# Perceiver-style stack: attentions, quantised MLP, context cross-attention, mixture of experts

A Trainium2 kernel in raw Bass, and a series of changes to it. Each change is traced through the code, then its result is given.

The activations stay in SBUF as `x_all`, and each layer runs as an `nc.Block` in which the engines are ordered by counted semaphores. The changes concern `context_attention`, which handles 32 contexts `n`, two per row tile `t`, and walks 13 key tiles `kt` for each. PE makes scores in `st`, the scalar engine writes exponentials into four `prob` slots (a ring of three plus one for the last tile), and PE adds the values into `av`. Pool sums the `p = 0` half into `acc[0]` and the vector engine the `p = 1` half into `acc[1]`; PE turns both sums into denominators in the PSUM tensor `misc`. The vector engine inverts them into `rden`, scales `summed` into `heads`, and adds the output product, which also lands in `misc`, to `x_all`.

## The inputs

The reference program's inputs, by name, type and shape:

~~~text
x: float32 [32, 64, 256]
ctx_512: float32 [32, 1601, 64]
L0_xattn_Wq: float32 [256, 256]
L0_xattn_Wkv_expand: float32 [512, 64]
L0_xattn_Wout: float32 [256, 256]
L0_attn_Wq: float32 [256, 256]
L0_attn_bq: float32 [256]
L0_attn_Wk: float32 [256, 256]
L0_attn_bk: float32 [256]
L0_attn_Wv: float32 [256, 256]
L0_attn_bv: float32 [256]
L0_attn_Wo: float32 [256, 256]
L0_attn_bo: float32 [256]
L0_ffn_w1: float32 [1024, 256]
L0_ffn_w2: float32 [256, 1024]
L1_xattn_Wq: float32 [2048, 256]
L1_xattn_w_kc_q: float32 [16, 128, 192]
L1_xattn_w_kc_kv: float32 [16, 128, 64]
L1_xattn_W_qr: float32 [16, 192, 64]
L1_xattn_W_kr: float32 [16, 64, 64]
L1_xattn_Wo: float32 [256, 2048]
L1_attn_Wq: float32 [256, 256]
L1_attn_Wk: float32 [256, 256]
L1_attn_Wv: float32 [256, 256]
L1_attn_Wo: float32 [256, 256]
L1_ffn_gate_w: float32 [16, 256]
L1_ffn_sgate_w: float32 [1, 256]
L1_ffn_w13: float32 [16, 352, 256]
L1_ffn_w2: float32 [16, 256, 176]
L1_ffn_shared_gate_up_w: float32 [1408, 256]
L1_ffn_shared_down_w: float32 [256, 704]
~~~

## The kernel

This version passes the check below. Parts that the changes do not touch are left out, as marked.

~~~python
import math
from contextlib import ExitStack
import numpy as np
import concourse.bass as bass
from concourse import mybir
F32 = mybir.dt.float32
F32R = mybir.dt.float32r
BF16 = mybir.dt.bfloat16
ALU = mybir.AluOpType
ACT = mybir.ActivationFunctionType
AX = mybir.AxisListType
P = 128
B, S, D = 32, 64, 256
NT = B * S // P
DC = D // P
H, DH = 16, 16
NP = H // 2
SLOTS = 2
ROUNDS = NT // SLOTS
EPS = 1e-5
SK = 1601
DCX = 64
FF = 1024
ROUND = 1.5 * 2.0 ** 23
LOWEST = -(2.0 - 2.0 ** -7) * 2.0 ** 127
LEAD = 1
class Steps:
    def __init__(self, engine, sem):
        self.engine, self.sem, self.base, self.n = engine, sem, 0, 0
    def start(self, base):
        self.base, self.n = base, 0
    def each(self, make):
        for g in range(SLOTS):
            last = make(g)
        self.done(last)
    def done(self, instruction):
        instruction.then_inc(self.sem, 1)
        self.n += 1
        self.engine.wait_ge(self.sem, self.base + self.n)
# ... lines 40 to 53 left out
def small_attention(nc, sb, pb, sem, kind, name, w, x_all, const, nth, steps_before):
    ident, identb, maskb, head4, onesbd = (const[k] for k in ("ident", "identb", "maskb", "head4", "onesbd"))
    G = range(SLOTS)
# ... lines 57 to 111 left out
    def is_first(r):
        return isinstance(r, int) and r == 0
    with nc.Block() as block:
        @block.gpsimd
        def _(pool):
# ... lines 117 to 120 left out
            with pool.Fori(0, ROUNDS) as r:
# ... lines 122 to 131 left out
                if kind == "bias":
                    for g in G:
                        x = x_all[:, bass.ds(r * SLOTS + g, 1), :]
                        pool.wait_ge(s_xn, r * SLOTS + before + g + 1)
                        pool.tensor_tensor(x, x, added[:, :].unsqueeze(1), ALU.add).then_inc(s_xb, 1)
        @block.tensor
        def _(pe):
# ... lines 139 to 141 left out
            def turn_x(r, g):
                pe.wait_ge(s_xn, r * SLOTS + before + g + 1)
                for c in range(DC):
                    last = pe.transpose(front[g][:, c * P:(c + 1) * P], xn[g][:, c * P:(c + 1) * P], ident[:, :])
                last.then_inc(s_xT, 1)
# ... lines 147 to 182 left out
            def scores(r, g):
                pe.wait_ge(s_x, LEAD + r * SLOTS + before)
                pe.wait_ge(s_qTc, r * SLOTS + before + g + 1)
                pe.wait_ge(s_kbd, r * SLOTS + before + g + 1)
# ... lines 187 to 197 left out
            def turn_probs(r, g):
                pe.wait_ge(s_exp, r * SLOTS + before + g + 1)
                for j in range(NP):
                    last = pe.transpose(score[g][:, j // 4, (j % 4) * P:(j % 4 + 1) * P],
# ... lines 202 to 216 left out
            def out(r, g):
                pe.wait_ge(s_on, r * SLOTS + before + g + 1)
                for c in range(DC):
                    last = pe.matmul(score[g][:, 1, 0:D], headsT[g][:, c, :], w["o"][:, c, :],
                                     start=(c == 0), stop=(c == DC - 1))
                last.then_inc(s_y, 1)
# ... lines 223 to 232 left out
        def _(act):
            def keep_xT(r, g):
                act.wait_ge(s_xT, r * SLOTS + before + g + 1)
                act.copy(xnT[g][:, :, :], front[g][:, 0:D]).then_inc(s_xTc, 1)
            def keep_qk(r, g):
                if kind == "context":
                    act.wait_ge(s_qk, LEAD + r * SLOTS + before + g + 1)
                    act.copy(qk[g][:, :], front[g][:, :]).then_inc(s_qkc, 1)
# ... lines 241 to 257 left out
            def exps(r, g):
                act.wait_ge(s_shift, r * SLOTS + before + g + 1)
                act.activation(prob[g][:, :, :], prob[g][:, :, :], ACT.Exp, scale=DH ** -0.5).then_inc(s_exp, 1)
            def keep_probT(r, g):
                act.wait_ge(s_pT, r * SLOTS + before + g + 1)
                act.copy(probT[g][:, 0:4, :], score[g][:, 0, :])
                act.copy(probT[g][:, 4:8, :], score[g][:, 1, :]).then_inc(s_pTc, 1)
# ... lines 265 to 267 left out
        def _(dve):
# ... lines 269 to 271 left out
            if kind == "bias":
                dve.wait_ge(s_bo, 1)
                dve.tensor_tensor(added[:, :], front[0][:, 0:D], w["bo"][:, :], ALU.add).then_inc(s_boc, 1)
            def normalise(r, slot):
                if slot:
                    return
# ... lines 278 to 281 left out
                for g in G:
                    dve.tensor_scalar(mv[g][:, 1:2], mv[g][:, 1:2], EPS, None, ALU.add).then_inc(s_var, 1)
                for g in G:
                    dve.wait_ge(s_rstd, r * SLOTS + before + g + 1)
                    dve.tensor_scalar(xn[g][:, :], x[g], mv[g][:, 0:1], rstd[g][:, 0:1], ALU.subtract, ALU.mult)\
                        .then_inc(s_xn, 1)
            def keep_qk(r, g):
# ... lines 289 to 291 left out
                if kind == "bias":
                    dve.tensor_tensor(qk[g][:, :], front[g][:, :], w["bqk"][:, :], ALU.add).then_inc(s_qkc, 1)
                else:
                    t2p = t2[g][:, :].rearrange("p (n e) -> p n e", e=2)
# ... lines 296 to 299 left out
                    step.done(dve.tensor_tensor(t2p[:, :, 1], fp[:, :, 0], sn[:, :, 1], ALU.mult))
                    dve.tensor_tensor(qk[g][:, :], t1[g][:, :], t2[g][:, :], ALU.add).then_inc(s_qkc, 1)
            def shift(r, g):
                dve.wait_ge(s_sc, r * SLOTS + before + g + 1)
# ... lines 304 to 307 left out
            def scale_heads(r, g):
                dve.wait_ge(s_o, r * SLOTS + before + g + 1)
                step.done(dve.reciprocal(rden[g][:, :], score[g][:, 0, D:2 * D]))
                dve.tensor_tensor(headsT[g][:, :, :], score[g][:, 0, 0:D].rearrange("p (c t) -> p c t", c=DC),
                                  rden[g][:, :].rearrange("p (c t) -> p c t", c=DC), ALU.mult).then_inc(s_on, 1)
            def update_x(r, g):
                dve.wait_ge(s_y, r * SLOTS + before + g + 1)
                if kind == "bias":
                    dve.wait_ge(s_xb, r * SLOTS + g + 1)
                x = x_all[:, bass.ds(r * SLOTS + g, 1), :]
                dve.tensor_tensor(x, score[g][:, 1, 0:D].unsqueeze(1), x, ALU.add).then_inc(s_x, 1)
            def start(r):
                step.start(r * dve_steps + steps_before + steps_ahead)
# ... lines 321 to 324 left out
CH, CK, CQ = 16, 128, 192
HALF = CQ // 2
CP = CH // 2
QW = CP * S
SKP = 1608
KQ = SKP // 4
KC = 402
NKC = SKP // KC
NKT = -(-SK // P)
NSUM = NKT - 1
PIECES = 16
# ... lines 336 to 342 left out
def absorb_weights(nc, sem, raw, wbig, mw, wvo):
    wq, wkcq, wqrT, wkrT, wkckv, woT = (raw[key] for key in ("wq", "wkcq", "wqrT", "wkrT", "wkckv", "woT"))
    with ExitStack() as prep:
        bank = [prep.enter_context(nc.psum_tensor(f"cx_prep{i}", [P, 512], F32)) for i in range(8)]
# ... lines 347 to 349 left out
        def big(pe, o, n):
            j, c = divmod(n, DC)
            for e in range(2):
                last = pe.matmul(o[:, e * CQ:(e + 1) * CQ], wq[:, 2 * j + e, c * P:(c + 1) * P],
                                 wkcq[:, 2 * j + e, :], start=True, stop=True)
            return last
# ... lines 356 to 363 left out
        def values(pe, o, j):
            for e in range(2):
                last = pe.matmul(o[DCX * e:DCX * e + DCX, 0:D], wkckv[:, 2 * j + e, :], woT[:, 2 * j + e, :],
                                 start=True, stop=True)
            return last
# ... lines 369 to 371 left out
        with nc.Block() as block:
            @block.tensor
            def _(pe):
                for n, (product, j, _, _) in enumerate(jobs):
                    if n >= 8:
                        pe.wait_ge(s_act if n % 2 else s_dve, (n - 8) // 2 + 1)
                    product(pe, bank[n % 8], j).then_inc(s_made, 1)
            @block.vector
            def _(dve):
                for n, (_, _, kept, w) in enumerate(jobs):
                    if n % 2 == 0:
                        dve.wait_ge(s_made, n + 1)
                        dve.tensor_copy(kept, bank[n % 8][:, 0:w]).then_inc(s_dve, 1)
            @block.scalar
            def _(act):
                for n, (_, _, kept, w) in enumerate(jobs):
                    if n % 2 == 1:
                        act.wait_ge(s_made, n + 1)
                        act.copy(kept, bank[n % 8][:, 0:w]).then_inc(s_act, 1)
def context_attention(nc, sb, pb, sem, a, x_all, const, wbig, mw, wvo):
# ... lines 392 to 394 left out
    ksin = sb("cx_ksin", [DCX, SKP])
    ctx = sb("cx_ctx", [DCX, SKP])
    ctxr = sb("cx_ctxr", [DCX, SKP])
    kr = sb("cx_kr", [DCX, SKP])
    k1 = [sb(f"cx_k1{i}", [P, SKP], F32R) for i in range(2)]
    k2 = [sb(f"cx_k2{i}", [P, SKP], F32R) for i in range(2)]
    kv = [sb(f"cx_kv{i}", [P, NKT, DCX]) for i in range(2)]
    q1 = [sb(f"cx_q1{i}", [P, 2, CP, S], F32R) for i in range(2)]
    q2 = [sb(f"cx_q2{i}", [P, 2, CP, S], F32R) for i in range(2)]
    qs = sb("cx_qs", [DCX, 2, CP, S])
    stats = sb("cx_stats", [P, 6])
    mv = sb("cx_mv", [P, 3])
    rstd = sb("cx_rstd", [P, 1])
    xn = sb("cx_xn", [P, D])
    xnT = sb("cx_xnT", [P, DC, P])
    turn = [sb(f"cx_turn{i}", [P, 2, 3, 2, S]) for i in range(2)]
    RING = 3
    prob = [sb(f"cx_prob{i}", [P, 2, QW]) for i in range(RING + 1)]
    acc = [sb(f"cx_acc{e}", [P, QW]) for e in range(2)]
    ones = sb("cx_ones", [P, DCX])
    identb = sb("cx_identb", [P, P], BF16)
    mhalf = sb("cx_mhalf", [P, PIECES // 2, 2])
    nmax = sb("cx_nmax", [P, PIECES // 2])
    nmh = sb("cx_nmh", [P, PIECES // 2], BF16)
    nml = sb("cx_nml", [P, PIECES // 2], BF16)
    rden = sb("cx_rden", [P, QW])
    summed = sb("cx_summed", [P, CP, S])
    heads = sb("cx_heads", [P, CP, 2, S])
    mx = [pb(f"cx_mx{i}", [P, 2, 512]) for i in range(2)]
    st = [pb(f"cx_st{e}", [P, 512]) for e in range(2)]
    av = pb("cx_av", [P, 512])
    misc = pb("cx_misc", [P, 512])
    load(nc, sem("cx_loaded"), [(tab[:, :, :, :], a["cx_tab"]), (kcos[:, :], a["cx_kcos"]),
                                (ksin[:, :], a["cx_ksin"])])
    s_set = sem("cx_padding_set")
    s_one = sem("cx_ones_set")
    s_ctx = sem("cx_context_loaded")
    s_rope = sem("cx_context_turned")
    s_kr = sem("cx_keys_summed")
    s_k1 = sem("cx_kh_kept")
    s_k2 = sem("cx_k2_kept")
    s_kl = sem("cx_kl_kept")
    s_kt = sem("cx_keys_transposed")
    s_kv = sem("cx_kv_kept")
    s_var = sem("cx_variance")
    s_rstd = sem("cx_rstd_made")
    s_xn = sem("cx_normalised")
    s_xT = sem("cx_x_turned")
    s_xTc = sem("cx_xT_kept")
    s_big = sem("cx_big_queries")
    s_rot = sem("cx_queries_rotated")
    s_eff = sem("cx_queries_made")
    s_q1a = sem("cx_even_q1_kept")
    s_q2a = sem("cx_even_q2_kept")
    s_q1b = sem("cx_odd_q1_kept")
    s_q2b = sem("cx_odd_q2_kept")
    s_mx = sem("cx_max_scores")
    s_mr = sem("cx_max_reduced")
    s_nm = sem("cx_negated_max")
    s_row = sem("cx_max_row")
    s_rowk = sem("cx_max_row_kept")
    s_st = sem("cx_scores")
    s_exp = sem("cx_exp")
    s_av = sem("cx_values_added")
    s_acc = [sem("cx_even_sum"), sem("cx_odd_sum")]
    s_sum = sem("cx_denominators")
    s_rcp = sem("cx_reciprocals")
    s_avk = sem("cx_summed_kept")
    s_hd = sem("cx_heads_scaled")
    s_out = sem("cx_out")
    s_x = sem("cx_x_updated")
    s_dve = sem("cx_dve_step")
    def nk(kt):
        return min(P, SK - kt * P)
    HEADS_AT = 2
    OUT_AT = 4
    TURN_AT = 6
    ROWS_AT = NKT - 3
    SUM_AT = (8, 9, 11, 12)
    def pieces(e, kt, third):
        start, end = 3 * (5 if e else 3), 3 * ROWS_AT
        first = lambda k: min(max(0, -(-(k - start) * PIECES // (end - start))), PIECES)
        return range(first(3 * kt + third), first(3 * kt + third + 1))
    def slot(kt):
        return kt % RING if kt < NKT - 1 else RING
    def batches(engine, before, batch):
        before()
        batch(0, 0, 0, True, True)
        with engine.Fori(0, NT - 2) as t:
            batch(2 * t + 1, t, 1, True, True)
# ... lines 485 to 488 left out
    def is_first(n):
        return isinstance(n, int) and n == 0
    with nc.Block() as block:
        @block.sync
        def _(sp):
            def fetch(n):
                sp.dma_start(ctx[:, :], a["cx_ctxT"][bass.ds(n, 1), :, :]).then_inc(s_ctx, 16)
                sp.dma_start(ctxr[:, :], a["cx_ctxrT"][bass.ds(n, 1), :, :]).then_inc(s_ctx, 16)
            fetch(0)
            with sp.Fori(1, B) as n:
                sp.wait_ge(s_kr, n * NKC)
                fetch(n)
        @block.gpsimd
        def _(pool):
            def rotate(n, c):
                cols = slice(c * KC, (c + 1) * KC)
                if c == 0:
                    pool.wait_ge(s_ctx, 32 * n + 32)
                pool.tensor_tensor(ctx[:, cols], ctx[:, cols], kcos[:, cols], ALU.mult)
                pool.tensor_tensor(ctxr[:, cols], ctxr[:, cols], ksin[:, cols], ALU.mult).then_inc(s_rope, 1)
            def root(t):
                pool.wait_ge(s_var, t + 1)
                pool.tensor_tensor(rstd[:, :], mv[:, 1:2], const["minus_half"][:, 0:1], ALU.pow).then_inc(s_rstd, 1)
            def add(n, kt):
                rows = slice(0, nk(kt))
                pool.wait_ge(s_exp, n * 2 * NKT + 2 * kt + 1)
                if kt == 1:
                    pool.wait_ge(s_sum, n)
                else:
                    pool.wait_ge(s_acc[0], n * NSUM + kt - 1)
                sofar = prob[0][rows, 0, :] if kt == 1 else acc[0][rows, :]
                pool.tensor_tensor(acc[0][rows, :], sofar, prob[slot(kt)][rows, 0, :], ALU.add)\
                    .then_inc(s_acc[0], 1)
            def before():
                for i in range(2):
                    pool.memset(k2[i][DCX:P, :].bitcast(F32), 0.0).then_inc(s_set, 1)
                    pool.memset(q2[i][DCX:P, :, :, :].bitcast(F32), 0.0).then_inc(s_set, 1)
                pool.wait_ge(s_set, 4)
                for i in range(2):
                    pool.memset(k2[i][DCX:DCX + 1, :].bitcast(F32), 1.0).then_inc(s_set, 1)
                pool.wait_ge(s_set, 6)
                root(0)
                for n in range(2):
                    for c in range(NKC):
                        rotate(n, c)
            def batch(n, t, e, more, next):
                for kt in range(1, NKT):
                    add(n, kt)
                    if more and kt % 2 == 1 and 3 <= kt < 3 + 2 * NKC:
                        rotate(n + 2, kt // 2 - 1)
                    if more and e == 0 and kt == ROWS_AT:
# ... lines 540 to 542 left out
        def _(pe):
# ... lines 544 to 584 left out
            def queries(t, j):
                if 2 <= j < CP + 2:
                    effective(t, j - 2)
                if j < CP:
                    big(t, j)
            def max_scores(t, n, e, i):
# ... lines 591 to 600 left out
                if not (is_first(n) and i < 2):
                    pe.wait_ge(s_mr, n * PIECES + max(i - 1, 0))
                q = q1[e][:, :, :, :].rearrange("p e j s -> p (e j s)")[:, (i // 2) * P:(i // 2 + 1) * P]
                for h in range(2):
# ... lines 605 to 607 left out
            def max_rows(n, p):
# ... lines 609 to 613 left out
                for i in range(4):
                    for part, (w, lo) in enumerate(((nmh, True), (nml, False))):
                        last = pe.matmul(misc[0:1, i * P:(i + 1) * P], w[:, 4 * p + i:4 * p + i + 1], identb[:, :],
                                         start=(part == 0), stop=(part == 1))
                last.then_inc(s_row, 1)
            def scores(n, e, kt, p):
                keys = slice(kt * P, kt * P + nk(kt))
                g = 2 * kt + p
                if not (is_first(n) and g < 2):
                    pe.wait_ge(s_exp, n * 2 * NKT + g - 1)
                if g == 0:
                    pe.wait_ge(s_rowk, 2 * n + 2)
                pe.matmul(st[p][0:nk(kt), :], k1[e][:, keys], q1[e][:, p, :, :], start=True, stop=False)
                pe.matmul(st[p][0:nk(kt), :], k2[e][:, keys], q2[e][:, p, :, :], start=False, stop=True)\
                    .then_inc(s_st, 1)
            def values(n, e, kt):
                pe.wait_ge(s_exp, n * 2 * NKT + 2 * kt + 2)
                if kt == 0:
                    pe.wait_ge(s_kv, 2 * n + 2)
                    if not is_first(n):
                        pe.wait_ge(s_avk, n)
                for p in range(2):
                    last = pe.matmul(av[DCX * p:DCX * p + DCX, :], kv[e][0:nk(kt), kt, :],
                                     prob[slot(kt)][0:nk(kt), p, :], start=(kt == 0), stop=(kt == NKT - 1))
                last.then_inc(s_av, 1)
            def denominators(n):
                for p in range(2):
                    pe.wait_ge(s_acc[p], (n + 1) * NSUM)
                pe.wait_ge(s_rowk, min(2 * n + 4, 2 * B) if isinstance(n, int) else 2 * n + 4)
                for p in range(2):
                    last = pe.matmul(misc[DCX * p:DCX * p + DCX, :], ones[:, :], acc[p][:, :], start=True, stop=True)
                last.then_inc(s_sum, 1)
            def out(t):
                pe.wait_ge(s_hd, 2 * t + 2)
                for j in range(CP):
                    last = pe.matmul(misc[:, 0:D], heads[:, j, :, :], wvo[:, j, :],
                                     start=(j == 0), stop=(j == CP - 1))
                last.then_inc(s_out, 1)
            def before():
                pe.wait_ge(s_set, 6)
                pe.wait_ge(s_one, 1)
                turn_keys(0, 0)
                turn_keys(0, 1)
                turn_x(0)
                for j in range(CP + 2):
                    queries(0, j)
                for i in range(PIECES):
                    max_scores(0, 0, 0, i)
                max_rows(0, 0)
                max_rows(0, 1)
                scores(0, 0, 0, 0)
                scores(0, 0, 0, 1)
            def batch(n, t, e, more, next):
                for kt in range(NKT):
                    if kt == 0 and more and e == 1:
                        turn_x(t + 1)
# ... lines 670 to 685 left out
                    if kt in (TURN_AT, TURN_AT + 1) and next:
                        if kt == TURN_AT and not is_first(n):
                            if e == 0:
                                pe.wait_ge(s_x, t)
                            else:
                                pe.wait_ge(s_hd, n)
                        turn_keys(n + 1, kt - TURN_AT)
                    if kt in (ROWS_AT, ROWS_AT + 1) and next:
# ... lines 694 to 698 left out
        def _(act):
            def keep_keys(n, e, k, s_k):
                act.wait_ge(s_kr, (n + 1) * NKC)
                if not isinstance(n, int) or n >= 2:
                    act.wait_ge(s_st, (n - 1) * 2 * NKT)
                act.copy(k[e][0:DCX, :], kr[:, :]).then_inc(s_k, 1)
            def keep_kv(n, e, q):
                act.wait_ge(s_kt, 2 * n + q + 1)
                if q == 0:
                    if not isinstance(n, int) or n >= 2:
                        act.wait_ge(s_av, (n - 1) * NKT)
                    act.copy(kv[e][:, 0:8, :], misc[:, :]).then_inc(s_kv, 1)
                else:
                    m = nk(NKT - 1)
                    act.copy(kv[e][:, 8:NKT - 1, :], misc[:, 0:(NKT - 9) * DCX])
                    act.copy(kv[e][0:m, NKT - 1, :], misc[0:m, (NKT - 9) * DCX:(NKT - 8) * DCX]).then_inc(s_kv, 1)
            def keep_x(t):
                act.wait_ge(s_xT, t + 1)
                act.copy(xnT[:, :, :], mx[0][:, 0, 0:D]).then_inc(s_xTc, 1)
            def keep_queries(t, g):
                act.wait_ge(s_eff, t * CP + 4 * g + 4)
                if g == 0 and not is_first(t):
                    act.wait_ge(s_st, (2 * t - 1) * 2 * NKT)
                    act.wait_ge(s_q2b, t)
                for e in range(2):
# ... lines 724 to 728 left out
            def odd_queries(t):
                if not is_first(t):
                    act.wait_ge(s_st, 2 * t * 2 * NKT)
                for up in range(2):
                    last = act.copy(q1[1][DCX * up:DCX * up + DCX, :, :, :], qs[:, :, :, :])
                last.then_inc(s_q1b, 1)
            def exps(n, kt):
                rows = slice(0, nk(kt))
                for p in range(2):
                    act.wait_ge(s_st, n * 2 * NKT + 2 * kt + p + 1)
                    if p == 0 and not (is_first(n) and (kt < RING or kt == NKT - 1)):
                        if kt == NKT - 1:
                            use, m = n - 1, NKT - 1
                        elif kt < RING:
                            use, m = n - 1, NKT - 1 - RING + kt
                        else:
                            use, m = n, kt - RING
                        act.wait_ge(s_av, use * NKT + m + 1)
                        for s in s_acc:
                            act.wait_ge(s, use * NSUM + max(m, 1))
                    act.activation(prob[slot(kt)][rows, p, :], st[p][rows, :], ACT.Exp).then_inc(s_exp, 1)
            def keep_rows(n, e, p):
                act.wait_ge(s_row, 2 * n + p + 1)
                act.copy(q2[e][DCX:DCX + 1, p, :, :], misc[0:1, :]).then_inc(s_rowk, 1)
            def keep_summed(n):
                act.wait_ge(s_av, (n + 1) * NKT)
                if not is_first(n):
                    act.wait_ge(s_hd, n)
                act.copy(summed[:, :, :], av[:, :]).then_inc(s_avk, 1)
            def before():
                act.wait_ge(s_set, 6)
                keep_keys(0, 0, k1, s_k1)
                keep_keys(0, 0, k2, s_k2)
                keep_kv(0, 0, 0)
                keep_kv(0, 0, 1)
                keep_x(0)
                for g in range(2):
                    keep_queries(0, g)
                keep_rows(0, 0, 0)
                keep_rows(0, 0, 1)
            def batch(n, t, e, more, next):
                for kt in range(NKT):
                    exps(n, kt)
                    if kt == 0 and not is_first(n):
# ... lines 773 to 790 left out
        def _(dve):
            step = Steps(dve, s_dve)
            def sum_keys(n, c):
                cols = slice(c * KC, (c + 1) * KC)
                dve.wait_ge(s_rope, n * NKC + c + 1)
                if c == 0 and not is_first(n):
                    dve.wait_ge(s_k2, n)
                    dve.wait_ge(s_kt, 2 * n)
                    dve.wait_ge(s_kl, n)
                dve.tensor_tensor(kr[:, cols], ctx[:, cols], ctxr[:, cols], ALU.add).then_inc(s_kr, 1)
            def keep_kl(n, e):
                dve.wait_ge(s_k1, n + 1)
                dve.wait_ge(s_kr, (n + 1) * NKC)
                dve.tensor_tensor(k1[e][DCX:P, :], kr[:, :], k1[e][0:DCX, :].bitcast(F32), ALU.subtract)\
                    .then_inc(s_kl, 1)
            def normalise(t, base):
# ... lines 807 to 810 left out
                step.done(dve.bn_aggr(mv[:, 0:2], stats[:, :]))
                dve.tensor_scalar(mv[:, 1:2], mv[:, 1:2], EPS, None, ALU.add).then_inc(s_var, 1)
                dve.wait_ge(s_rstd, t + 1)
                if not is_first(t):
                    dve.wait_ge(s_xT, t)
                dve.tensor_scalar(xn[:, :], x, mv[:, 0:1], rstd[:, 0:1], ALU.subtract, ALU.mult).then_inc(s_xn, 1)
            def rotate(t, j):
                dve.wait_ge(s_big, t * CP + j + 1)
                if j >= 2:
                    dve.wait_ge(s_eff, t * CP + j - 1)
                q = mx[j % 2][:, 0, 0:3 * P].rearrange("p (m b s) -> p m b s", b=2, s=S)
                for cs in range(2):
                    last = dve.tensor_tensor(turn[j % 2][:, cs, :, :, :], q,
                                             tab[:, cs, :, :].unsqueeze(2).broadcast_to([P, 3, 2, S]), ALU.mult)
                last.then_inc(s_rot, 1)
# ... lines 826 to 828 left out
                    q = mx[g][DCX * e:DCX * e + DCX, 1, :].rearrange("p (j b s) -> p j b s", b=2, s=S)
                    last = dve.tensor_tensor(q2[0][0:DCX, e, 4 * g:4 * g + 4, :], q[:, :, 0, :],
                                             q1[0][0:DCX, e, 4 * g:4 * g + 4, :].bitcast(F32), ALU.subtract)
                last.then_inc(s_q2a, 1)
            def odd_queries(t):
                dve.wait_ge(s_q1b, t + 1)
                dve.tensor_tensor(q2[1][0:DCX, :, :, :], qs[:, :, :, :], q1[1][0:DCX, :, :, :].bitcast(F32),
                                  ALU.subtract).then_inc(s_q2b, 1)
            def reduce_max(n, i):
                dve.wait_ge(s_mx, n * PIECES + i + 1)
                dve.tensor_reduce(mhalf[:, i // 2, i % 2:i % 2 + 1], mx[i % 2][:, :, 0:KQ], AX.XY, ALU.max)\
                    .then_inc(s_mr, 1)
            def negate_max(n, base):
                step.start(base)
                dve.wait_ge(s_mr, (n + 1) * PIECES)
                step.done(dve.tensor_reduce(nmax[:, :], mhalf[:, :, :], AX.X, ALU.max, negate=True))
                step.done(dve.tensor_copy(nmh[:, :], nmax[:, :]))
                dve.tensor_tensor(nml[:, :], nmax[:, :], nmh[:, :], ALU.subtract).then_inc(s_nm, 1)
            def add(n, kt):
                rows = slice(0, nk(kt))
                dve.wait_ge(s_exp, n * 2 * NKT + 2 * kt + 2)
                if kt == 1:
                    dve.wait_ge(s_sum, n)
                else:
                    dve.wait_ge(s_acc[1], n * NSUM + kt - 1)
                sofar = prob[0][rows, 1, :] if kt == 1 else acc[1][rows, :]
                dve.tensor_tensor(acc[1][rows, :], sofar, prob[slot(kt)][rows, 1, :], ALU.add)\
                    .then_inc(s_acc[1], 1)
            def invert(n, half):
                dve.wait_ge(s_sum, n + 1)
                cols = slice(half * QW // 2, (half + 1) * QW // 2)
                dve.reciprocal(rden[:, cols], misc[:, cols]).then_inc(s_rcp, 1)
            def scale_heads(n, e):
                dve.wait_ge(s_rcp, 2 * n + 2)
                dve.wait_ge(s_avk, n + 1)
                dve.tensor_tensor(heads[:, :, e, :], summed[:, :, :], rden[:, :].rearrange("p (j s) -> p j s", s=S),
                                  ALU.mult).then_inc(s_hd, 1)
            def update_x(t):
                dve.wait_ge(s_out, t + 1)
                x = x_all[:, bass.ds(t, 1), :]
                dve.tensor_tensor(x, misc[:, 0:D].unsqueeze(1), x, ALU.add).then_inc(s_x, 1)
            def before():
                dve.memset(ones[:, :], 1.0)
                dve.tensor_copy(identb[:, :], ident[:, :]).then_inc(s_one, 1)
                normalise(0, 0)
                for c in range(NKC):
                    sum_keys(0, c)
                keep_kl(0, 0)
                for j in range(CP):
                    rotate(0, j)
                    if j == 5:
                        split(0, 0)
                split(0, 1)
                for c in range(NKC):
                    sum_keys(1, c)
                for i in range(PIECES):
                    reduce_max(0, i)
                negate_max(0, 2)
            def batch(n, t, e, more, next):
                base = 4 + 6 * t + (4 if e else 0)
                for kt in range(NKT):
                    for third in range(3):
                        if third == 1 and kt:
                            add(n, kt)
                        if third < 2 and more and e == 1 and kt < CP // 2:
                            rotate(t + 1, 2 * kt + third)
                        if next:
                            for i in pieces(e, kt, third):
                                reduce_max(n + 1, i)
                    if kt == 0 and e == 0:
                        odd_queries(t)
                    if kt == 1 and next:
                        keep_kl(n + 1, 1 - e)
                    if kt in (HEADS_AT, HEADS_AT + 1) and not is_first(n):
                        invert(n - 1, kt - HEADS_AT)
                        if kt == HEADS_AT + 1:
                            scale_heads(n - 1, 1 - e)
                    if kt in (3, 4) and more and e == 1:
                        split(t + 1, kt - 3)
                    if kt == OUT_AT + 1 and e == 0 and not is_first(n):
                        update_x(t - 1)
                    if more and kt in SUM_AT:
                        sum_keys(n + 2, SUM_AT.index(kt))
                    if more and e == 0 and kt == ROWS_AT:
                        normalise(t + 1, base + (2 if next else 0))
                    if next and kt == ROWS_AT - 1:
                        negate_max(n + 1, base)
# ... lines 916 to 919 left out
            update_x(NT - 1)
def context_layout(inp, a, rows, spread):
    f = np.float32
    a["cx_wq"] = inp["L1_xattn_Wq"].reshape(CH, CK, D).transpose(1, 0, 2)
# ... lines 924 to 931 left out
    def angles(n, dim):
        inv = f(1.0) / f(10000.0) ** (np.arange(0, dim, 2, dtype=f) / f(dim))
        g = np.arange(n, dtype=f)[:, None] * inv[None, :].astype(f)
        return np.repeat(np.cos(g), 2, axis=1).astype(f), np.repeat(np.sin(g), 2, axis=1).astype(f)
# ... lines 936 to 946 left out
    a["cx_ctxrT"] = np.roll(ctxT, DCX // 2, axis=1)
def quantise_rows(dve, step, rows, q_out, amax, inv, back, tmp, signal):
    step.each(lambda g: dve.tensor_reduce(amax[g], rows[g], AX.X, ALU.max, apply_absolute_value=True))
    step.each(lambda g: dve.tensor_scalar(amax[g], amax[g], 1e-5, None, ALU.max))
# ... lines 951 to 956 left out
    for g in range(SLOTS):
        dve.tensor_scalar(q_out[g], tmp[g], -128.0, None, ALU.max).then_inc(signal, 1)
def quantised_mlp(nc, sb, pb, sem, a, x_all, const, sem_later, later):
    ident = const["ident"]
    name = "f0"
    G = range(SLOTS)
    FC = FF // P
# ... lines 964 to 968 left out
    with ExitStack() as prep:
        def psb(nm, shape, dt=F32):
            return prep.enter_context(nc.sbuf_tensor(nm, shape, dt))
        def ppb(nm, shape, dt=F32):
            return prep.enter_context(nc.psum_tensor(nm, shape, dt))
# ... lines 974 to 1056 left out
    with nc.Block() as block:
# ... lines 1058 to 1065 left out
        def _(pe):
            def turn_y1(r, g):
                pe.wait_ge(s_y1, r * SLOTS + g + 1)
                for c in range(DC):
                    last = pe.transpose(turned[g][:, c, :], y1[g][:, c * P:(c + 1) * P], identb[:, :])
                last.then_inc(s_y1T, 1)
# ... lines 1072 to 1080 left out
            def turn_y2(r, g):
                pe.wait_ge(s_y2, r * SLOTS + g + 1)
                for i in range(FC):
                    last = pe.transpose(turned[g][:, i, :], y2[g][:, i * P:(i + 1) * P], identb[:, :])
                last.then_inc(s_y2T, 1)
            def down_product(r, g):
                pe.wait_ge(s_y2Tc, r * SLOTS + g + 1)
                if not (isinstance(r, int) and r == 0):
                    pe.wait_ge(s_x, r * SLOTS)
                for i in range(FC):
                    last = pe.matmul(front[g][:, 0:D], y2T[g][:, i, :], w2T[:, i, :], start=(i == 0), stop=(i == FC - 1))
# ... lines 1092 to 1095 left out
            def keep_y1T(r, g):
                act.wait_ge(s_y1T, r * SLOTS + g + 1)
                act.copy(y1T[g][:, :, :], turned[g][:, 0:DC, :]).then_inc(s_y1Tc, 1)
            def gelu(r, g):
                act.wait_ge(s_hid, r * SLOTS + g + 1)
                act.activation(hid[g][:, :], hid[g][:, :], ACT.Gelu_apprx_tanh).then_inc(s_gelu, 1)
            def keep_y2T(r, g):
                act.wait_ge(s_y2T, r * SLOTS + g + 1)
                act.copy(y2T[g][:, :, :], turned[g][:, :, :]).then_inc(s_y2Tc, 1)
            rounds(act, (keep_y1T, gelu), ((keep_y1T, 1), (keep_y2T, 0), (gelu, 1)))
        @block.vector
        def _(dve):
            step = Steps(dve, s_dve)
            def normalise(r, slot):
                if slot:
                    return
# ... lines 1112 to 1115 left out
                for g in G:
                    dve.tensor_scalar(mv[g][:, 1:2], mv[g][:, 1:2], EPS, None, ALU.add).then_inc(s_var, 1)
                dve.wait_ge(s_rstd, r * SLOTS + SLOTS)
                step.each(lambda g: dve.tensor_scalar(xn[g][:, :], x[g], mv[g][:, 0:1], rstd[g][:, 0:1],
# ... lines 1120 to 1123 left out
            def hidden(r, g):
                dve.wait_ge(s_up, r * SLOTS + g + 1)
                dve.scalar_tensor_tensor(out=hid[g][:, :], in0=up[g][:, :], scalar=back[g][:, 0:1], in1=s1row[:, :],
                                         op0=ALU.mult, op1=ALU.mult).then_inc(s_hid, 1)
            def quantise_hidden(r, slot):
                if slot:
                    return
# ... lines 1131 to 1134 left out
            def update_x(r, g):
                if g:
                    return
                dve.wait_ge(s_down, r * SLOTS + SLOTS)
                step.each(lambda g: dve.scalar_tensor_tensor(
                    out=tmp[g][:, 0:D], in0=front[g][:, 0:D], scalar=back[g][:, 1:2], in1=s2row[:, :],
                    op0=ALU.mult, op1=ALU.mult))
                for g in G:
                    x = x_all[:, bass.ds(r * SLOTS + g, 1), :]
                    dve.tensor_tensor(x, tmp[g][:, 0:D].unsqueeze(1), x, ALU.add).then_inc(s_x, 1)
            step.start(0)
            rounds(dve, (normalise, hidden), ((normalise, 1), (quantise_hidden, 0), (hidden, 1), (update_x, 0)),
                   lambda r: step.start(r * dve_steps + steps_ahead))
E, TOPK, FE = 16, 4, 176
NE = 20
NF = NE * FE
NFC = -(-NF // P)
# ... lines 1152 to 1160 left out
def experts_mlp(nc, sb, pb, sem, x_all, const, wgu, wd, wr, before):
    ident = const["ident"]
    G = range(SLOTS)
# ... lines 1164 to 1176 left out
    RING = 3
# ... lines 1178 to 1184 left out
    NQ = NFC // 4
    LAST = [min(-(-(512 * (q + 1)) // FE), NE) - 1 for q in range(NQ)]
    TURN = {min(LAST[q] + 2, NE): q for q in range(NQ)}
# ... lines 1188 to 1204 left out
    FRONT_STEPS = 9
    def rounds(engine, tile):
        with engine.Fori(0, ROUNDS - 1) as r:
            for g in G:
                tile(r * SLOTS + g, g, True)
        for g in G:
            tile((ROUNDS - 1) * SLOTS + g, g, g + 1 < SLOTS)
    with nc.Block() as block:
        @block.gpsimd
        def _(pool):
            def root(t, g):
                pool.wait_ge(s_var, t + 1)
                pool.tensor_tensor(rstd[g][:, :], mv[g][:, 1:2], const["minus_half"][:, 0:1], ALU.pow)\
                    .then_inc(s_rstd, 1)
            def tile(t, g, follows):
                if follows:
                    root(t + 1, 1 - g)
# ... lines 1222 to 1224 left out
        def _(pe):
            pe.sem_inc(s_turn, LEAD)
            def turn_x(t, g):
                pe.wait_ge(s_xn, t + 1)
                for c in range(DC):
                    last = pe.transpose(front[:, c * P:(c + 1) * P], xn[g][:, c * P:(c + 1) * P], ident[:, :])
                last.then_inc(s_xT, 1)
# ... lines 1232 to 1257 left out
            def down(t, q):
                pe.wait_ge(s_turnc, LEAD + t * NQ + q + 1)
                if q == 0:
                    pe.wait_ge(s_x, LEAD + t)
                for k in range(4 * q, 4 * q + 4):
                    n = min(P, NF - k * P)
                    last = pe.matmul(acc[:, 0:D], hidT[q % 2][0:n, k % 4, :], wd[0:n, k, :],
                                     start=(k == 0), stop=(k == NFC - 1))
                if q == NQ - 1:
                    last.then_inc(s_acc, 1)
            def tile(t, g, follows):
                for e in range(NE):
# ... lines 1270 to 1287 left out
            def keep_xT(t, g):
                act.wait_ge(s_xT, t + 1)
                act.copy(xnT[g][:, :, :], front[:, 0:D]).then_inc(s_xTc, 1)
            def router_exp(t, g):
                act.wait_ge(s_lg, t + 1)
                act.activation(rw[g][:, 0:E], logit[g][:, 0:E], ACT.Exp, bias=nmax[g][:, 0:1],
                               accum_out=rsum[g][:, 0:1])
                act.activation(rw[g][:, E:E + 1], logit[g][:, E:E + 1], ACT.Exp, scale=-1.0).then_inc(s_rx, 1)
            def silus(t, e):
                act.wait_ge(s_gu, t * NE + e + 1)
                act.activation(silu[e % RING][:, :], gu[e % RING][:, 0:FE], ACT.Silu).then_inc(s_silu, 1)
# ... lines 1299 to 1320 left out
        def _(dve):
# ... lines 1322 to 1324 left out
            def normalise(t, g):
# ... lines 1326 to 1328 left out
                step.done(dve.bn_aggr(mv[g][:, 0:2], stats[g][:, :]))
                dve.tensor_scalar(mv[g][:, 1:2], mv[g][:, 1:2], EPS, None, ALU.add).then_inc(s_var, 1)
                dve.wait_ge(s_rstd, t + 1)
                dve.tensor_scalar(xn[g][:, :], x, mv[g][:, 0:1], rstd[g][:, 0:1], ALU.subtract, ALU.mult)\
                    .then_inc(s_xn, 1)
            def logits(t, g):
                dve.wait_ge(s_rl, t + 1)
                step.done(dve.tensor_copy(logit[g][:, :], front[:, 0:E + 1]))
                dve.tensor_reduce(nmax[g][:, :], logit[g][:, 0:E], AX.X, ALU.max, negate=True).then_inc(s_lg, 1)
            def coefficients(t, g):
                dve.wait_ge(s_rx, t + 1)
# ... lines 1340 to 1361 left out
            def update_x(t):
                dve.wait_ge(s_acc, t + 1)
                x = x_all[:, bass.ds(t, 1), :]
                dve.tensor_tensor(x, acc[:, 0:D].unsqueeze(1), x, ALU.add).then_inc(s_x, 1)
            def tile(t, g, follows):
                for e in range(NE):
# ... lines 1368 to 1379 left out
            rounds(dve, tile)
def more_layout(inp, a, rows, spread):
    context_layout(inp, a, rows, spread)
    f = np.float32
# ... lines 1384 to 1397 left out
        def _(sp):
            for dst, src in pairs[0::2]:
                sp.dma_start(dst, src).then_inc(sem_loaded, 16)
            for dst, src in later:
                sp.dma_start(dst, src).then_inc(sem_later, 16)
            sp.wait_ge(sem_loaded, 16 * len(pairs))
        @block.scalar
        def _(act):
            for dst, src in pairs[1::2]:
                act.dma_start(dst, src).then_inc(sem_loaded, 16)
def await_load(nc, sem_loaded, pairs):
    with nc.Block() as block:
        @block.sync
        def _(sp):
            sp.wait_ge(sem_loaded, 16 * len(pairs))
# ... lines 1413 to 1424 left out
def perceiver(nc, a, out):
    with ExitStack() as whole:
        semaphores = {}
        def sem(name):
            if name not in semaphores:
                semaphores[name] = whole.enter_context(nc.semaphore(name))
            return semaphores[name]
        def holder(stack):
            def sb(name, shape, dt=F32):
                return stack.enter_context(nc.sbuf_tensor(name, shape, dt))
            def pb(name, shape, dt=F32):
                return stack.enter_context(nc.psum_tensor(name, shape, dt))
# ... lines 1437 to 1452 left out
            def _(dve):
                dve.tensor_copy(const["identb"][:, :], const["ident"][:, :])
                dve.tensor_copy(const["maskb"][:, :], const["mask"][:, :]).then_inc(sem("s_const_cast"), 1)
# ... lines 1456 to 1488 left out
            def _(sp):
                sp.dma_start(out.rearrange("(t p) d -> p t d", p=P), x_all[:, :, :]).then_inc(s_out, 16)
                sp.wait_ge(s_out, 16)
GROUPS = (("a0", None), ("a1", None), ("f0", "cx"), ("a2", "moe"))
def _layout(inp):
    f = np.float32
    def rows(m):
        n, k = m.shape
        return m.T.reshape(k // P, P, n).transpose(1, 0, 2)
    def spread(v):
        return np.broadcast_to(v, (P,) + v.shape)
    def halves(m):
        u, c, i, e = np.meshgrid(np.arange(2), np.arange(2), np.arange(2), np.arange(2), indexing="ij")
        head = (8 * c + 4 * u + 2 * i + e).reshape(NP, 2).T
        columns = head[:, :, None] * DH + np.arange(DH)
        return m[..., columns].reshape(m.shape[:-1] + (2, P))
# ... lines 1505 to 1526 left out
    a["a2_cos"] = np.tile(np.repeat(cos, 2, axis=1), (1, 2 * H))
    a["a2_sin"] = np.tile(np.stack([-sin, sin], axis=2).reshape(P, DH), (1, 2 * H))
    more_layout(inp, a, rows, spread)
    return {k: np.ascontiguousarray(v) for k, v in a.items()}
def kernel(**inputs):
# ... lines 1532 to 1535 left out
    aps = {k: nc.dram_tensor(f"in_{k}", v.shape, mybir.dt.from_np(v.dtype), kind="ExternalInput").ap()
           for k, v in arrays.items()}
    out = nc.dram_tensor("out_x", (B * S, D), F32, kind="ExternalOutput").ap()
# ... lines 1539 to 1542 left out
~~~

## The check

Each version is built for the chip and then run in the instruction-level simulator with its race detector on. The run must end, and the outputs must be finite and agree with the reference within bounds. A version can fail by a data race (a PSUM bank conflict among them), a semaphore race, a deadlock, NaN or inf, wrong values, a read of memory that it has not written, or a refusal by the build. The simulator fills memory that was never written with NaN and refuses most reads of bytes that still belong to an earlier tile.

## Change 1, to the kernel above

~~~diff
--- before.py
+++ after.py
@@ -857,7 +857,7 @@
             def invert(n, half):
                 dve.wait_ge(s_sum, n + 1)
                 cols = slice(half * QW // 2, (half + 1) * QW // 2)
-                dve.reciprocal(rden[:, cols], misc[:, cols]).then_inc(s_rcp, 1)
+                dve.reciprocal(misc[:, cols], misc[:, cols]).then_inc(s_rcp, 1)
             def scale_heads(n, e):
                 dve.wait_ge(s_rcp, 2 * n + 2)
                 dve.wait_ge(s_avk, n + 1)
~~~

The change makes `invert` write its reciprocals into `misc`, over the denominators that it reads, in place of `rden`. Two things are to be checked: whether no other engine touches `misc` between the matmuls of `denominators` and the end of both halves of `invert`, and whether `rden` holds the reciprocals when `scale_heads` reads it.

The two halves of `invert` take columns 0 to 255 and 256 to 511 of `misc`, and each writes exactly the columns it reads. Both wait for `s_sum` at n + 1, the increment on the last matmul of `denominators`. `scale_heads` still waits for `s_rcp` at 2n + 2 before it counts `s_hd`. PE waits for `s_hd` or the later `s_x` before `turn_keys`, and `out` waits for `s_hd`. `denominators(31)` waits for `s_acc[1]` at 384, whose last increment comes from `add(31, 12)`, queued on the vector engine behind that `s_rcp` wait for n = 30. The first place holds.

`rden` is allocated by `sb("cx_rden", [P, QW])`, and its writer was the changed line in `invert`. The reciprocals now go to `misc`, but `scale_heads` still passes `rden[:, :].rearrange("p (j s) -> p j s", s=S)`.

In batch n = 1 at kt = 3, `scale_heads(0, 0)` finds `s_rcp` at 2 and reads 512 columns of `rden` that received nothing. The count is met while the tensor was never written, so the version reads memory that it has not written.

Verdict: it reads memory that it has not written, or goes out of bounds.

Result: the version read memory that it had not written, or went out of bounds.

~~~text
RuntimeError: Attempt to read data for sbuf tensor cx_rden (id: 168) accessed memory that's potentially conflicting with
  - f0_y21 (line 1434, 
~~~

## Change 2, to the kernel above

~~~diff
--- before.py
+++ after.py
@@ -410,14 +410,13 @@
     turn = [sb(f"cx_turn{i}", [P, 2, 3, 2, S]) for i in range(2)]
     RING = 3
     prob = [sb(f"cx_prob{i}", [P, 2, QW]) for i in range(RING + 1)]
-    acc = [sb(f"cx_acc{e}", [P, QW]) for e in range(2)]
+    acc = sb("cx_acc", [P, 2, QW])
     ones = sb("cx_ones", [P, DCX])
     identb = sb("cx_identb", [P, P], BF16)
     mhalf = sb("cx_mhalf", [P, PIECES // 2, 2])
     nmax = sb("cx_nmax", [P, PIECES // 2])
     nmh = sb("cx_nmh", [P, PIECES // 2], BF16)
     nml = sb("cx_nml", [P, PIECES // 2], BF16)
-    rden = sb("cx_rden", [P, QW])
     summed = sb("cx_summed", [P, CP, S])
     heads = sb("cx_heads", [P, CP, 2, S])
     mx = [pb(f"cx_mx{i}", [P, 2, 512]) for i in range(2)]
@@ -456,7 +455,7 @@
     s_st = sem("cx_scores")
     s_exp = sem("cx_exp")
     s_av = sem("cx_values_added")
-    s_acc = [sem("cx_even_sum"), sem("cx_odd_sum")]
+    s_acc = sem("cx_exp_sum")
     s_sum = sem("cx_denominators")
     s_rcp = sem("cx_reciprocals")
     s_avk = sem("cx_summed_kept")
@@ -511,14 +510,13 @@
                 pool.tensor_tensor(rstd[:, :], mv[:, 1:2], const["minus_half"][:, 0:1], ALU.pow).then_inc(s_rstd, 1)
             def add(n, kt):
                 rows = slice(0, nk(kt))
-                pool.wait_ge(s_exp, n * 2 * NKT + 2 * kt + 1)
+                pool.wait_ge(s_exp, n * 2 * NKT + 2 * kt + 2)
                 if kt == 1:
                     pool.wait_ge(s_sum, n)
                 else:
-                    pool.wait_ge(s_acc[0], n * NSUM + kt - 1)
-                sofar = prob[0][rows, 0, :] if kt == 1 else acc[0][rows, :]
-                pool.tensor_tensor(acc[0][rows, :], sofar, prob[slot(kt)][rows, 0, :], ALU.add)\
-                    .then_inc(s_acc[0], 1)
+                    pool.wait_ge(s_acc, n * NSUM + kt - 1)
+                sofar = prob[0][rows, :, :] if kt == 1 else acc[rows, :, :]
+                pool.tensor_tensor(acc[rows, :, :], sofar, prob[slot(kt)][rows, :, :], ALU.add).then_inc(s_acc, 1)
             def before():
                 for i in range(2):
                     pool.memset(k2[i][DCX:P, :].bitcast(F32), 0.0).then_inc(s_set, 1)
@@ -637,11 +635,12 @@
                                      prob[slot(kt)][0:nk(kt), p, :], start=(kt == 0), stop=(kt == NKT - 1))
                 last.then_inc(s_av, 1)
             def denominators(n):
-                for p in range(2):
-                    pe.wait_ge(s_acc[p], (n + 1) * NSUM)
+                pe.wait_ge(s_acc, (n + 1) * NSUM)
+                if isinstance(n, int) and n > 0:
+                    pe.wait_ge(*((s_hd, n) if n % 2 else (s_x, n // 2)))
                 pe.wait_ge(s_rowk, min(2 * n + 4, 2 * B) if isinstance(n, int) else 2 * n + 4)
                 for p in range(2):
-                    last = pe.matmul(misc[DCX * p:DCX * p + DCX, :], ones[:, :], acc[p][:, :], start=True, stop=True)
+                    last = pe.matmul(misc[DCX * p:DCX * p + DCX, :], ones[:, :], acc[:, p, :], start=True, stop=True)
                 last.then_inc(s_sum, 1)
             def out(t):
                 pe.wait_ge(s_hd, 2 * t + 2)
@@ -744,8 +743,7 @@
                         else:
                             use, m = n, kt - RING
                         act.wait_ge(s_av, use * NKT + m + 1)
-                        for s in s_acc:
-                            act.wait_ge(s, use * NSUM + max(m, 1))
+                        act.wait_ge(s_acc, use * NSUM + max(m, 1))
                     act.activation(prob[slot(kt)][rows, p, :], st[p][rows, :], ACT.Exp).then_inc(s_exp, 1)
             def keep_rows(n, e, p):
                 act.wait_ge(s_row, 2 * n + p + 1)
@@ -844,24 +842,14 @@
                 step.done(dve.tensor_reduce(nmax[:, :], mhalf[:, :, :], AX.X, ALU.max, negate=True))
                 step.done(dve.tensor_copy(nmh[:, :], nmax[:, :]))
                 dve.tensor_tensor(nml[:, :], nmax[:, :], nmh[:, :], ALU.subtract).then_inc(s_nm, 1)
-            def add(n, kt):
-                rows = slice(0, nk(kt))
-                dve.wait_ge(s_exp, n * 2 * NKT + 2 * kt + 2)
-                if kt == 1:
-                    dve.wait_ge(s_sum, n)
-                else:
-                    dve.wait_ge(s_acc[1], n * NSUM + kt - 1)
-                sofar = prob[0][rows, 1, :] if kt == 1 else acc[1][rows, :]
-                dve.tensor_tensor(acc[1][rows, :], sofar, prob[slot(kt)][rows, 1, :], ALU.add)\
-                    .then_inc(s_acc[1], 1)
             def invert(n, half):
                 dve.wait_ge(s_sum, n + 1)
                 cols = slice(half * QW // 2, (half + 1) * QW // 2)
-                dve.reciprocal(rden[:, cols], misc[:, cols]).then_inc(s_rcp, 1)
+                dve.reciprocal(misc[:, cols], misc[:, cols]).then_inc(s_rcp, 1)
             def scale_heads(n, e):
                 dve.wait_ge(s_rcp, 2 * n + 2)
                 dve.wait_ge(s_avk, n + 1)
-                dve.tensor_tensor(heads[:, :, e, :], summed[:, :, :], rden[:, :].rearrange("p (j s) -> p j s", s=S),
+                dve.tensor_tensor(heads[:, :, e, :], summed[:, :, :], misc[:, :].rearrange("p (j s) -> p j s", s=S),
                                   ALU.mult).then_inc(s_hd, 1)
             def update_x(t):
                 dve.wait_ge(s_out, t + 1)
@@ -888,8 +876,6 @@
                 base = 4 + 6 * t + (4 if e else 0)
                 for kt in range(NKT):
                     for third in range(3):
-                        if third == 1 and kt:
-                            add(n, kt)
                         if third < 2 and more and e == 1 and kt < CP // 2:
                             rotate(t + 1, 2 * kt + third)
                         if next:
~~~

The change merges the two sums into one `acc`, added by Pool alone and counted by one `s_acc`, and keeps the reciprocals in `misc` instead of `rden`. Two things are to be checked: whether each wait on `s_acc` covers both halves of `prob` and `acc`, and whether every later PE write into `misc` comes after `scale_heads` has read it.

`exps` counts `s_exp` once per half, so `2 * kt + 2` covers both halves of tile `kt`. One Pool instruction then adds both halves and counts `s_acc` once, 12 per n. Slot `kt % RING` last held tile kt - 3, or tile 9 + kt of the previous n; the extra slot held tile 12. `use * NSUM + max(m, 1)` is the count of the `add` that read that tile, tile 0 being read by `add(n, 1)`. `denominators` waits for all 12, and `add(n, 1)` waits for `s_sum` at n before overwriting `acc`.

`scale_heads(n - 1, 1 - e)` brings `s_hd` to n. In batch n, `turn_keys` waits for `s_hd` at n when e = 1; when e = 0 it waits for `s_x` at t, which follows `out(t - 1)` and its `s_hd` wait at 2t = n. `denominators(31)` has no following keys, but its new wait asks for `s_hd` at 31; `denominators(30)` asks for `s_x` at 15. `out` waits for `s_hd` at 2t + 2. `max_rows` at `ROWS_AT` comes after `turn_keys` in PE's order, and so does `denominators(n)`, which needs the scores of tile 12 of n. Each PE write follows the read.

Verdict: it passes the check.

Result: the version passed the check.

## Change 3, on top of change 2

~~~diff
--- before.py
+++ after.py
@@ -510,7 +510,7 @@
                 pool.tensor_tensor(rstd[:, :], mv[:, 1:2], const["minus_half"][:, 0:1], ALU.pow).then_inc(s_rstd, 1)
             def add(n, kt):
                 rows = slice(0, nk(kt))
-                pool.wait_ge(s_exp, n * 2 * NKT + 2 * kt + 2)
+                pool.wait_ge(s_exp, n * 2 * NKT + 2 * kt + 1)
                 if kt == 1:
                     pool.wait_ge(s_sum, n)
                 else:
~~~

The change lowers by one the count of `s_exp` for which Pool's `add` waits before it sums a key tile. Two things are to be checked: whether the `s_acc` waits in `exps` keep a `prob` slot from being rewritten before `add` has read it, and whether both halves of `prob[slot(kt)]` are written before `add` reads them.

`add` still counts `s_acc` on the one instruction that reads `prob[slot(kt)][rows, :, :]`, and an increment attached to an instruction fires on its completion. `exps` waits for `use * NSUM + max(m, 1)`, the count of the `add` that read the slot's former tile. When that count is reached, both halves have been read, so the slot is not rewritten too early.

The writes are counted per half: for n = 0 the scalar engine brings `s_exp` to 1 and 2 with tile 0, to 3 with tile 1, p = 0, and to 4 with tile 1, p = 1. `add(0, 1)` now waits for `2 * kt + 1` = 3, and its other wait, `s_sum` at 0, is already met.

At 3 both halves of `prob[0]` are complete, but of `prob[1]` only `[:, 0, :]` is. The fourth `ACT.Exp`, which writes `[:, 1, :]`, has its own wait for `s_st` at 4 and may not have begun. Pool reads that half with nothing ordering it behind the write, which is a data race on `prob[1]`.

Verdict: it fails with a data race.

Result: the version failed with a data race.

~~~text
RaceCondition: Single-core race (core 0)
READ(cx_prob1) without proper synchronization with prior op WRITE(cx_prob1) which is Activation instruction #469, but this READ is only synchronized with Activation instructions through #468.
Prior Instruction I-4573 : ACT Activation wait:S[cx_scores]>=4 out=[dt.float32@cx_prob1_set+512:[[1024, 128], [1, 512]]] in=[dt.float32@cx_st1_set:[[512, 128], [1, 512]], 0, 1, 0] func=ActivationFunctionType.Exp  update:S[cx_exp]++1
Current Instruction I-2208 :  PL TensorTensor wait:S[cx_denominators]>=0 out=[dt.float32@cx_acc_set:[[1024, 128], [1, 1024]]] in=[dt.float32@cx_prob0_set:[[1024, 128], [1, 1024]], dt.float32@cx_prob1_set:[[1024, 128], [1, 1024]]] op=AluOpType.add  update:S[cx_exp_sum]++1
~~~
